# A change to a kernel

A Trainium2 kernel in raw Bass. Each change is traced through the code before it is run; then its result is given, and at the end why.

## The inputs

The reference program's inputs, by name, type and shape:

~~~text
x: float32 [128, 32, 128]
cond_1024: float32 [128, 128]
L0_cond_Wx: float32 [128, 128]
L0_cond_Wh: float32 [128, 128]
L0_cond_b: float32 [128]
L0_ffn_w_gate: float32 [384, 128]
L0_ffn_w_up: float32 [384, 128]
L0_ffn_w_down: float32 [128, 384]
~~~

## The kernel

This version passes the check below. Parts that the changes do not touch are left out, as marked.

~~~python
from contextlib import ExitStack
import concourse.bass as bass
from concourse import mybir
F32 = mybir.dt.float32
F32R = mybir.dt.float32r
ALU = mybir.AluOpType
ACT = mybir.ActivationFunctionType
AX = mybir.AxisListType
P = 128
EXACT = 11
GRID = 2.0 ** -19
GRID_BIAS = 1.5 * 2.0 ** 23 * GRID
COND_SCALE = 8.0
Q4 = 4
RING = 8
TANH_CLAMP = 7.99881172180175781
TANH_SMALL = 0.0004
TANH_NUM = [-2.76076847742355e-16, 2.00018790482477e-13, -8.60467152213735e-11,
            5.12229709037114e-08, 1.48572235717979e-05, 6.37261928875436e-04,
            4.89352455891786e-03]
TANH_DEN = [1.19825839466702e-06, 1.18534705686654e-04, 2.26843463243900e-03,
            4.89352518554385e-03]
ROUND_BIAS = 1.5 * 2.0 ** 23
SETUP_ZEROED = 8
SETUP_DONE = SETUP_ZEROED + 4 + 2 * 7 + 2 * 7 + 2
TAIL_OPS = 9 + 6 * 17 + 24
def exact_steps(nc, x_sb, hsT, ident, x, cond, Wx, Wh, b):
    with ExitStack() as ctx:
        def sb(name, shape, dt=F32):
            return ctx.enter_context(nc.sbuf_tensor(name, shape, dt))
        def psum(name, shape):
            return ctx.enter_context(nc.psum_tensor(name, shape, F32))
        def sem(name):
            return ctx.enter_context(nc.semaphore(name))
        products = [psum(f"products{i}", [P, 2, Q4, P]) for i in range(2)]
# ... lines 36 to 47 left out
        p1 = [sb(f"p1_{i}", [P, 2, Q4, P]) for i in range(2)]
        H = sb("H", [P, RING, 2, P])
        H_moved = sb("H_moved", [P, 2, P])
        A = sb("A", [P, 2, P])
        low = sb("low", [P, 2, P])
        r = sb("r", [P, 2, P])
        shift = [sb(f"shift{i}", [P, 2, P]) for i in range(2)]
        h_now = sb("h_now", [P, P])
        b_rows = sb("b_rows", [P, P])
        hscale = sb("hscale", [P, 1])
        spare = [EXACT + 1]
        def in_spare(shape):
            slots = 1
            for n in shape[1:-1]:
                slots *= n
            v = hsT[:, spare[0]:spare[0] + slots, :]
            spare[0] += slots
            assert spare[0] <= hsT.shape[1]
            if len(shape) == 2:
                return v.rearrange("p a n -> p (a n)")
            if len(shape) == 5:
                return v.rearrange("p (a b c) n -> p a b c n", a=shape[1], b=shape[2])
            return v
        z, zc, sq, small1 = (in_spare([P, P]) for _ in range(4))
        poly, prod, rsum, back = (in_spare([P, 2, P]) for _ in range(4))
        cross = in_spare([P, 2, 2, 2, P])
        sq_split = H[:, 1, :, :].bitcast(F32R)
        poly_split = H[:, 2:4, :, :].bitcast(F32R)
        coef = sb("coef", [P, 7, 2])
        small = sb("small", [P, P])
        w_piece = [H[:, 2 * c:2 * c + 2, :, :].bitcast(F32R).rearrange("p a b h -> p (a b) h") for c in range(2)]
        mask = sb("mask", [P, 32])
        x_in, cond_in, w_in, b_in = sem("x_in"), sem("cond_in"), sem("w_in"), sem("b_in")
        mask_ready = sem("mask_ready")
        setup_done = sem("setup_done")
        act_setup = sem("act_setup")
        split_ready = sem("split_ready")
        x_high = sem("x_high")
        x_low = sem("x_low")
# ... lines 87 to 99 left out
        tanh_op = sem("tanh_op")
        LINKS = P
        BLOCKS = LINKS // RING
        QUADS = LINKS // Q4
        CREDIT = RING
        SHIFTS = BLOCKS + 3
        block = ctx.enter_context(nc.Block())
        @block.sync
        def _(sp):
            sp.dma_start(x_sb[:, :, :], x).then_inc(x_in, 16)
            sp.dma_start(h_now[:, :], cond).then_inc(cond_in, 16)
            for c, W in enumerate((Wx, Wh)):
                for q in range(4):
                    sp.dma_start(p1[c][32 * q:32 * q + 32, 0, :, :],
                                 W.rearrange("(g j) h -> j g h", j=32)).then_inc(w_in, 16)
            sp.dma_start(b_rows[:, :], b.partition_broadcast(P)).then_inc(b_in, 16)
        @block.gpsimd
        def _(pool):
            nc.gpsimd.memset(mask[:, :], 0.0).then_inc(mask_ready, 1)
            nc.gpsimd.memset(ident[:, :], 0.0).then_inc(mask_ready, 1)
# ... lines 120 to 129 left out
            with pool.Fori(0, EXACT) as t:
                pool.wait_ge(x_high, t + 1)
                nc.gpsimd.tensor_tensor(x_now[:, :, :, 32:64], x_sb[:, bass.ds(t, 1), :]
                                        .rearrange("p t (g j) -> p g t j", j=32).broadcast_to([P, 4, 2, 32]),
                                        x_now[:, :, :, 0:32].bitcast(F32), ALU.subtract).then_inc(x_low, 1)
                pool.wait_ge(carried, 2 * CREDIT + t * (2 * LINKS))
                pool.wait_ge(shift_made, t * SHIFTS + 3)
                nc.gpsimd.tensor_tensor(H[:, RING - 1, :, :], shift[0][:, :, :], shift[0][:, :, :],
                                        ALU.add).then_inc(moved, 1)
                with pool.Fori(0, BLOCKS // 2) as i:
                    for half in range(2):
# ... lines 141 to 143 left out
                        nc.gpsimd.tensor_tensor(H_moved[:, :, :], H[:, RING - 1, :, :], shift[1 - half][:, :, :],
                                                ALU.add).then_inc(moved, 1)
                        for m in range(RING):
                            k = i * (2 * RING) + (half * RING + m)
# ... lines 148 to 154 left out
                            nc.gpsimd.tensor_tensor(
                                H[:, m, :, :], H_moved[:, :, :] if m == 0 else H[:, m - 1, :, :],
                                p1[m // Q4][:, :, m % Q4, :], ALU.add).then_inc(grid_sum, 1)
        @block.scalar
        def _(act):
            act.wait_ge(x_in, 16)
            act.wait_ge(setup_done, SETUP_DONE)
            with act.Fori(0, EXACT) as t:
                nc.scalar.copy(x_now[:, :, :, 0:32], x_sb[:, bass.ds(t, 1), :]
                               .rearrange("p t (g j) -> p g t j", j=32).broadcast_to([P, 4, 2, 32])).then_inc(x_high, 1)
                act.wait_ge(transposed, t + 1)
                for c in range(2):
# ... lines 167 to 173 left out
                with act.Fori(0, BLOCKS) as i:
                    for u in range(2):
                        act.wait_ge(p1_ready, t * QUADS + i * 2 + (u + 1))
                        act.wait_ge(grid_sum, t * LINKS + i * RING + (u * Q4 + Q4))
                        nc.scalar.copy(p1[u][:, :, :, :], products[u][:, :, :, :]).then_inc(p1_copied, 1)
            act.wait_ge(transposed, EXACT + 1)
            nc.scalar.copy(hsT[:, EXACT, :], state_T[:, 0:P]).then_inc(state_stored, 1)
        @block.tensor
        def _(pe):
            ones_quad = ones[:, :, :].broadcast_to([P, Q4, P])
            def transpose_state():
                nc.tensor.transpose(state_T[:, 0:P], h_now[:, :], ident[:, :]).then_inc(transposed, 1)
            pe.wait_ge(mask_ready, 7)
            pe.wait_ge(setup_done, SETUP_DONE)
            with pe.Fori(0, EXACT) as t:
                pe.wait_ge(split_ready, t + 1)
                pe.wait_ge(x_low, t + 1)
                for c, split in ((0, x_now), (1, h_split)):
                    for g in range(4):
                        nc.tensor.transpose(split_T[:, c, g, :],
                                            split[:, g, :, :].bitcast(F32).rearrange("p a b -> p (a b)"),
                                            ident[:, :])
                transpose_state()
                for g in range(4):
                    with pe.Fori(0, 4) as i:
                        pe.wait_ge(stationary_ready, t * 2 + 2)
                        for u in range(2):
                            pe.wait_ge(low_done, t * (2 * LINKS) + i * (2 * RING) + 2 * (g * 32 + u * Q4 + Q4))
                            for c in range(2):
                                out = products[u][:, c, :, :]
                                rhs = moving[c][:, g, bass.ds(i * RING + u * Q4, Q4), :]
                                nc.tensor.matmul(out, bias_in[:, :], ones_quad, start=True, stop=False)
                                nc.tensor.matmul(out, st_all[c][:, g, :], rhs, start=False, stop=False)
                                last = nc.tensor.matmul(out, bias_out[:, :], ones_quad, start=False, stop=True)
                            last.then_inc(p1_ready, 1)
                            pe.wait_ge(p1_copied, t * QUADS + i * 2 + (g * 8 + u + 1))
                            for c in range(2):
                                out = products[u][:, c, :, :]
                                rhs = moving[c][:, g, bass.ds(i * RING + u * Q4, Q4), :]
                                for st in (st_hh, st_hl, st_ll):
                                    last = nc.tensor.matmul(out, st[c][:, g, :], rhs, start=False,
                                                            stop=(st is st_ll), skip_group_check=True)
                            last.then_inc(p2_ready, 1)
            pe.wait_ge(split_ready, EXACT + 1)
            pe.wait_ge(state_stored, EXACT)
            transpose_state()
        @block.vector
        def _(dve):
            n_setup = [0]
            def setup(ins):
                n_setup[0] += 1
                ins.then_inc(setup_done, 1)
                dve.wait_ge(setup_done, n_setup[0])
            def f(ap):
                return ap.bitcast(F32)
            for c in range(2):
                for st in (st_hh, st_hl, st_ll):
# ... lines 231 to 243 left out
            for c in range(2):
                w = p1[c][:, 0, :, :]
                setup(nc.vector.tensor_copy(w_piece[c][:, :, :], w))
                for q in (1, 2):
                    s = slice(32 * q, 32 * q + 32)
                    setup(nc.vector.tensor_tensor(w_piece[c][s, :, :], w[s, :, :],
                                                  f(w_piece[c][s, :, :]), ALU.subtract))
                for g in range(4):
                    setup(nc.vector.tensor_tensor(
                        moving[c][:, g, :, :],
                        f(w_piece[c][:, g, :]).rearrange("p (a h) -> p a h", a=1).broadcast_to([P, 32, P]),
                        mask[:, :].rearrange("p (k a) -> p k a", a=1).broadcast_to([P, 32, P]), ALU.mult))
            dve.wait_ge(cond_in, 16)
            setup(nc.vector.tensor_scalar(h_now[:, :], h_now[:, :], 1.0 / COND_SCALE, None, ALU.mult))
            n_op = [0]
            now = [None]
            def op(ins):
                n_op[0] += 1
                ins.then_inc(tanh_op, 1)
                dve.wait_ge(tanh_op, now[0] * TAIL_OPS + n_op[0] if now[0] is not None else n_op[0])
            hv = h_now[:, :].rearrange("p (g a j) -> p g a j", a=1, j=32).broadcast_to([P, 4, 2, 32])
            h_hi, h_lo = h_split[:, :, :, 0:32], h_split[:, :, :, 32:64]
            setup(nc.vector.tensor_copy(h_hi, hv))
            nc.vector.tensor_tensor(h_lo, hv, f(h_hi), ALU.subtract) \
                .then_inc(split_ready, 1)
            assert n_setup[0] == SETUP_DONE
            nc.vector.memset(A[:, :, :], 0.0).then_inc(carried, 2 * CREDIT)
            nc.vector.memset(low[:, :, :], 0.0).then_inc(low_done, 2 * CREDIT)
            nc.vector.memset(r[:, :, :], 0.0).then_inc(grid_sum, CREDIT)
            dve.wait_ge(b_in, 16)
            with dve.Fori(0, EXACT) as t:
                now[0] = t
                n_op[0] = 0
                dve.wait_ge(carried, 2 * CREDIT + t * (2 * LINKS))
                dve.wait_ge(low_done, 2 * CREDIT + t * (2 * LINKS))
                nc.vector.memset(A[:, :, :], 0.0).then_inc(shift_made, 1)
                nc.vector.memset(shift[0][:, :, :], 0.0).then_inc(shift_made, 1)
                nc.vector.memset(shift[1][:, :, :], 0.0).then_inc(shift_made, 1)
                with dve.Fori(0, BLOCKS // 2) as i:
                    for half in range(2):
                        dve.wait_ge(shift_made, t * SHIFTS + i * 2 + (half + 3))
                        dve.wait_ge(carried, 2 * CREDIT + t * (2 * LINKS) + i * (4 * RING) + half * 2 * RING)
                        nc.vector.tensor_tensor(A[:, :, :], A[:, :, :], shift[1 - half][:, :, :],
                                                ALU.subtract).then_inc(shifted, 1)
                        dve.wait_ge(shifted, t * BLOCKS + i * 2 + (half + 1))
                        for m in range(RING):
# ... lines 290 to 292 left out
                            if m == Q4:
                                dve.wait_ge(carried, 2 * CREDIT + t * (2 * LINKS) + k * 2)
                                nc.vector.tensor_scalar(shift[half][:, :, :], A[:, :, :], GRID_BIAS, -GRID_BIAS,
                                                        ALU.add, ALU.add).then_inc(shift_made, 1)
                            for c in range(2):
                                if m:
                                    dve.wait_ge(carried, 2 * CREDIT + t * (2 * LINKS) + k * 2 + (c - 1))
                                nc.vector.tensor_tensor(low[:, c, :], A[:, c, :], products[m // Q4][:, c, m % Q4, :],
                                                        ALU.subtract).then_inc(low_done, 1)
                            dve.wait_ge(grid_sum, CREDIT + t * LINKS + k + 1)
                            for c in range(2):
                                dve.wait_ge(low_done, 2 * CREDIT + t * (2 * LINKS) + k * 2 + (c + 1))
                                nc.vector.tensor_tensor(r[:, c, :], H[:, m, c, :], low[:, c, :],
                                                        ALU.add).then_inc(rounded, 1)
                            for c in range(2):
                                dve.wait_ge(rounded, t * (2 * LINKS) + k * 2 + (c + 1))
                                nc.vector.tensor_tensor(A[:, c, :], r[:, c, :], H[:, m, c, :],
                                                        ALU.subtract).then_inc(carried, 1)
                dve.wait_ge(shift_made, t * SHIFTS + SHIFTS)
                op(nc.vector.tensor_tensor(zc[:, :], r[:, 0, :], b_rows[:, :], ALU.add))
                op(nc.vector.scalar_tensor_tensor(out=z[:, :], in0=r[:, 1, :], scalar=hscale[:, 0:1],
                                                  in1=zc[:, :], op0=ALU.mult, op1=ALU.add))
                op(nc.vector.memset(hscale[:, :], 1.0))
                op(nc.vector.tensor_scalar(zc[:, :], z[:, :], -TANH_CLAMP, TANH_CLAMP, ALU.max, ALU.min))
                op(nc.vector.tensor_tensor(sq[:, :], zc[:, :], zc[:, :], ALU.mult))
                def split(dst_hi, dst_lo, src):
                    op(nc.vector.tensor_copy(dst_hi, src))
                    op(nc.vector.tensor_tensor(dst_lo, src, f(dst_hi), ALU.subtract))
                split(sq_split[:, 0, :], sq_split[:, 1, :], sq[:, :])
                op(nc.vector.memset(poly[:, 0, :], TANH_NUM[0]))
                op(nc.vector.memset(poly[:, 1, :], TANH_DEN[0]))
                sq_b = sq[:, :].rearrange("p (a n) -> p a n", a=1)
                for j in range(1, 7):
                    lanes = 1 if j < 4 else 2
                    shape = [P, lanes, P]
                    v = poly[:, 0:lanes, :]
                    add = coef[:, j, 0:lanes].rearrange("p (a b) -> p a b", b=1).broadcast_to(shape)
                    split(poly_split[:, 0, 0:lanes, :], poly_split[:, 1, 0:lanes, :], v)
                    op(nc.vector.tensor_tensor(prod[:, 0:lanes, :], sq_b.broadcast_to(shape), v, ALU.mult))
                    op(nc.vector.tensor_tensor(rsum[:, 0:lanes, :], prod[:, 0:lanes, :], add, ALU.add))
                    op(nc.vector.tensor_tensor(back[:, 0:lanes, :], rsum[:, 0:lanes, :], add, ALU.subtract))
                    for s in range(2):
                        sp_ = f(sq_split[:, s, :]).rearrange("p (a n) -> p a n", a=1).broadcast_to(shape)
                        for u in range(2):
                            op(nc.vector.tensor_tensor(cross[:, s, u, 0:lanes, :], sp_,
                                                       f(poly_split[:, u, 0:lanes, :]), ALU.mult))
                    rest = cross[:, 0, 0, 0:lanes, :]
                    op(nc.vector.tensor_tensor(rest, rest, back[:, 0:lanes, :], ALU.subtract))
                    for s, u in ((0, 1), (1, 0), (1, 1)):
                        op(nc.vector.tensor_tensor(rest, rest, cross[:, s, u, 0:lanes, :], ALU.add))
                    op(nc.vector.tensor_tensor(back[:, 0:lanes, :], rsum[:, 0:lanes, :],
                                               back[:, 0:lanes, :], ALU.subtract))
                    op(nc.vector.tensor_tensor(back[:, 0:lanes, :], add, back[:, 0:lanes, :], ALU.subtract))
                    op(nc.vector.tensor_tensor(rest, rest, back[:, 0:lanes, :], ALU.add))
                    op(nc.vector.tensor_tensor(v, rsum[:, 0:lanes, :], rest, ALU.add))
                num, den, rcp, q0, rem = poly[:, 0, :], poly[:, 1, :], prod[:, 0, :], prod[:, 1, :], back[:, 0, :]
                op(nc.vector.tensor_tensor(num, zc[:, :], num, ALU.mult))
                op(nc.vector.reciprocal(rcp, den))
                op(nc.vector.tensor_tensor(q0, num, rcp, ALU.mult))
                split(poly_split[:, 0, 0, :], poly_split[:, 1, 0, :], q0)
                split(poly_split[:, 0, 1, :], poly_split[:, 1, 1, :], den)
                first = True
                for s in range(2):
                    for u in range(2):
                        op(nc.vector.tensor_tensor(back[:, 1, :], f(poly_split[:, s, 0, :]),
                                                   f(poly_split[:, u, 1, :]), ALU.mult))
                        op(nc.vector.tensor_tensor(rem, num if first else rem, back[:, 1, :], ALU.subtract))
                        first = False
                op(nc.vector.tensor_tensor(rem, rem, rcp, ALU.mult))
                op(nc.vector.tensor_scalar(small1[:, :], z[:, :], -TANH_SMALL, None, ALU.is_gt))
                op(nc.vector.scalar_tensor_tensor(out=small[:, :], in0=z[:, :], scalar=TANH_SMALL,
                                                  in1=small1[:, :], op0=ALU.is_lt, op1=ALU.mult))
                op(nc.vector.tensor_scalar(small1[:, :], small[:, :], -1.0, 1.0, ALU.mult, ALU.add))
                op(nc.vector.tensor_tensor(z[:, :], z[:, :], small[:, :], ALU.mult))
                op(nc.vector.tensor_tensor(q0, q0, rem, ALU.add))
                op(nc.vector.tensor_tensor(q0, q0, small1[:, :], ALU.mult))
                op(nc.vector.tensor_tensor(h_now[:, :], q0, z[:, :], ALU.add))
                op(nc.vector.tensor_copy(h_hi, hv))
                assert n_op[0] == TAIL_OPS, n_op[0]
                nc.vector.tensor_tensor(h_lo, hv, f(h_hi), ALU.subtract) \
                    .then_inc(split_ready, 1)
def rest(nc, x_sb, hsT, ident, Wx, Wh, b, w_gate, w_up, w_down, out):
    T = 32
    I = w_gate.shape[0]
    M = I // P
    TOK = T * P
    CH = 512
    NCH = TOK // CH
    QMAX = 32767.0
    with ExitStack() as ctx:
        def sb(name, shape, dt=F32):
            return ctx.enter_context(nc.sbuf_tensor(name, shape, dt))
        def psum(name, shape):
            return ctx.enter_context(nc.psum_tensor(name, shape, F32))
        def sem(name):
            return ctx.enter_context(nc.semaphore(name))
        REST = T - EXACT
# ... lines 390 to 431 left out
        XG = (REST + 3) // 4
        tokens = hsT[:, 1:T + 1, :].rearrange("p t n -> p (t n)")
        HS, UP, GATE, GS, O = range(5)
        @block.sync
        def _(sp):
            sp.dma_start(wx[:, :], Wx).then_inc(w_in, 16)
            sp.dma_start(wh[:, :], Wh).then_inc(w_in, 16)
            sp.dma_start(b_col[:, :], b.rearrange("(h a) -> h a", a=1)).then_inc(w_in, 16)
            sp.dma_start(w_raw[:, 0, :, :], w_up.rearrange("(m o) i -> o m i", o=P)).then_inc(wd_in, 16)
            sp.dma_start(w_raw[:, 1, :, :], w_gate.rearrange("(m o) i -> o m i", o=P)).then_inc(wd_in, 16)
            sp.dma_start(w_raw[:, 2, :, :], w_down.rearrange("o (m i) -> o m i", i=P)).then_inc(wd_in, 16)
            for c in range(NCH):
                sp.wait_ge(summed, c + 1)
                sp.dma_start(out[:, 4 * c:4 * c + 4, :], x_sb[:, 4 * c:4 * c + 4, :]).then_inc(stored, 16)
            sp.wait_ge(stored, 16 * NCH)
        @block.tensor
        def _(pe):
            for j in range(XG):
                if j >= 2:
                    pe.wait_ge(turned_out, j - 1)
                for u in range(min(4, REST - 4 * j)):
                    last = nc.tensor.transpose(t_ps[j % 2][:, u * P:(u + 1) * P],
                                               x_sb[:, EXACT + 4 * j + u, :], ident[:, :])
                last.then_inc(turned, 1)
            pe.wait_ge(w_in, 48)
            pe.wait_ge(turned_out, XG)
            with pe.Fori(0, REST) as t:
                pe.wait_ge(state_ready, t + 1)
                nc.tensor.matmul(z_ps[:, 0:P], wx[:, :], xT[:, bass.ds(t, 1), :], start=True, stop=False)
                nc.tensor.matmul(z_ps[:, 0:P], wh[:, :], hsT[:, bass.ds(t + EXACT, 1), :],
                                 start=False, stop=True).then_inc(z_ready, 1)
            pe.wait_ge(w_ready, 1)
            for j in range(3):
                if XG + j >= 2:
                    pe.wait_ge(turned_out, XG + j - 1)
                for m in range(M):
                    last = nc.tensor.transpose(t_ps[(XG + j) % 2][:, m * P:(m + 1) * P],
                                               w_raw[:, j, m, :], ident[:, :])
                last.then_inc(turned, 1)
            pe.wait_ge(turned_out, XG + 3)
            n = 0
            for c in range(NCH):
                pe.wait_ge(h_quantised, c + 1)
                for j in range(2):
                    for m in range(M):
                        if n >= 4:
                            pe.wait_ge(y_copied, n - 3)
                        nc.tensor.matmul(y_ps[n % 4][:, :], wT[:, j, m, :], tokens[:, c * CH:(c + 1) * CH],
                                         start=True, stop=True).then_inc(y_ready, 1)
                        n += 1
            for c in range(NCH):
                pe.wait_ge(o_quantised, c + 1)
                if c >= 4:
                    pe.wait_ge(summed, c - 3)
                for u in range(4):
                    for m in range(M):
# ... lines 488 to 491 left out
        @block.scalar
        def _(act):
            act.wait_ge(w_in, 48)
            nc.scalar.copy(b_use[:, :], b_col[:, :]).then_inc(state_ready, 1)
# ... lines 496 to 513 left out
        @block.gpsimd
        def _(pool):
            for i, n in ((HS, 1), (UP, 2), (GATE, 2), (GS, 2 + M + 1), (O, 2 + M + 2)):
                pool.wait_ge(peak_ready, n)
                nc.gpsimd.partition_all_reduce(peak_all[:, i:i + 1], peak[:, i:i + 1], P,
                                               bass.bass_isa.ReduceOp.absmax).then_inc(peak_shared, 1)
        @block.vector
        def _(dve):
            n_op = [0]
            def op(ins):
                n_op[0] += 1
                ins.then_inc(v_op, 1)
                dve.wait_ge(v_op, n_op[0])
            for j in range(XG):
                dve.wait_ge(turned, j + 1)
# ... lines 529 to 540 left out
            op(nc.vector.tensor_scalar(wb, wb, -8.0, 7.0, ALU.max, ALU.min))
            nc.vector.tensor_tensor(wb, wb, per_w[1], ALU.mult).then_inc(w_ready, 1)
            for j in range(3):
                dve.wait_ge(turned, XG + j + 1)
                nc.vector.tensor_copy(wT[:, j, :, :].rearrange("p m o -> p (m o)"),
                                      t_ps[(XG + j) % 2][:, 0:M * P]).then_inc(turned_out, 1)
            def scales(i, n):
                dve.wait_ge(peak_shared, n)
                op(nc.vector.tensor_scalar(scale[:, i:i + 1], peak_all[:, i:i + 1], 1.0 / QMAX, 1e-12,
                                           ALU.mult, ALU.max))
                op(nc.vector.reciprocal(inv[:, i:i + 1], scale[:, i:i + 1]))
            def quantise(v, i, done=None, by=1):
                op(nc.vector.tensor_scalar(v, v, inv[:, i:i + 1], ROUND_BIAS, ALU.mult, ALU.add))
                last = nc.vector.tensor_scalar(v, v, ROUND_BIAS, scale[:, i:i + 1], ALU.subtract, ALU.mult)
                if done is None:
                    op(last)
                else:
                    last.then_inc(done, by)
            dve.wait_ge(state_ready, REST + 1)
            nc.vector.tensor_reduce(peak[:, HS:HS + 1], tokens, AX.X, ALU.max,
                                    apply_absolute_value=True).then_inc(peak_ready, 1)
            scales(HS, 1)
            for c in range(NCH):
                quantise(tokens[:, c * CH:(c + 1) * CH], HS, h_quantised)
            for n in range(2 * M * NCH):
# ... lines 566 to 569 left out
                nc.vector.tensor_reduce(amax[:, UP + j, at:at + 1], y, AX.X, ALU.max,
                                        apply_absolute_value=True).then_inc(y_peaked, 1)
            dve.wait_ge(y_peaked, 2 * M * NCH)
            op(nc.vector.tensor_reduce(peak[:, UP:UP + 1], amax[:, UP, 0:M * NCH], AX.X, ALU.max))
            nc.vector.tensor_reduce(peak[:, GATE:GATE + 1], amax[:, GATE, 0:M * NCH], AX.X,
                                    ALU.max).then_inc(peak_ready, 1)
            scales(UP, 2)
            scales(GATE, 3)
# ... lines 578 to 580 left out
            for m in range(M):
# ... lines 582 to 588 left out
                nc.vector.tensor_reduce(amax[:, GS, m:m + 1], g, AX.X, ALU.max,
                                        apply_absolute_value=True).then_inc(peak_ready, 1)
            dve.wait_ge(peak_ready, 2 + M)
            nc.vector.tensor_reduce(peak[:, GS:GS + 1], amax[:, GS, 0:M], AX.X, ALU.max).then_inc(peak_ready, 1)
            scales(GS, 4)
            for m in range(M):
                quantise(gate[:, m, :], GS)
                op(nc.vector.tensor_tensor(up[:, m, :], gate[:, m, :], up[:, m, :], ALU.mult))
                op(nc.vector.tensor_reduce(amax[:, O, m:m + 1], up[:, m, :], AX.X, ALU.max,
                                           apply_absolute_value=True))
            nc.vector.tensor_reduce(peak[:, O:O + 1], amax[:, O, 0:M], AX.X, ALU.max).then_inc(peak_ready, 1)
            scales(O, 5)
            for c in range(NCH):
                quantise(up[:, :, c * CH:(c + 1) * CH], O, o_quantised)
            for c in range(NCH):
                dve.wait_ge(down_ready, c + 1)
                xv = x_sb[:, 4 * c:4 * c + 4, :].rearrange("p t d -> p (t d)")
                nc.vector.tensor_tensor(xv, xv, y_ps[c % 4][:, :], ALU.add).then_inc(summed, 1)
def build(nc, x, cond, Wx, Wh, b, w_gate, w_up, w_down, out):
    with ExitStack() as ctx:
        x_sb = ctx.enter_context(nc.sbuf_tensor("x_sb", [P, 32, P], F32))
        hsT = ctx.enter_context(nc.sbuf_tensor("hsT", [P, 33, P], F32))
        ident = ctx.enter_context(nc.sbuf_tensor("ident", [P, P], F32))
        exact_steps(nc, x_sb, hsT, ident, x, cond, Wx, Wh, b)
        rest(nc, x_sb, hsT, ident, Wx, Wh, b, w_gate, w_up, w_down, out)
def kernel(x, cond_1024, L0_cond_Wx, L0_cond_Wh, L0_cond_b, L0_ffn_w_gate, L0_ffn_w_up, L0_ffn_w_down):
    import numpy as np
    import concourse.bacc as bacc
    from concourse.bass_utils import run_bass_kernel_spmd
    nc = bacc.Bacc("TRN2", target_bir_lowering=False, num_devices=1)
    given = dict(x=x, cond=cond_1024, Wx=L0_cond_Wx, Wh=L0_cond_Wh, b=L0_cond_b, w_gate=L0_ffn_w_gate,
                 w_up=L0_ffn_w_up, w_down=L0_ffn_w_down)
    arrays = {f"in_{k}": np.ascontiguousarray(v) for k, v in given.items()}
    ins = [nc.dram_tensor(k, v.shape, F32, kind="ExternalInput").ap() for k, v in arrays.items()]
    out = nc.dram_tensor("out", arrays["in_x"].shape, F32, kind="ExternalOutput").ap()
    build(nc, *ins, out)
    return run_bass_kernel_spmd(nc, [arrays], core_ids=[0]).results[0]["out"]
~~~

## The check

Each version is built for the chip and then run in the instruction-level simulator with its race detector on. The run must end, and the outputs must be finite and agree with the reference within bounds. A version can fail by a data race, a semaphore race, a deadlock, NaN or inf, wrong values, a read of memory that it has not written, or a refusal by the build. The simulator fills memory that was never written with NaN and refuses most reads of bytes that still belong to an earlier tile. The race detector takes semaphore waits and drains, with what follows from them, as order. Queue order serves between TensorE's matmuls and transposes, except in the row-tile case below; on another engine it does not order a compute instruction's write after an earlier compute instruction's read, whatever the distance. It also counts as data races, when nothing orders them, two engines on one PSUM bank and 32-partition quadrant, reads included; two matmuls from different row tiles of one tiling mode into one bank and quadrant; and two Pool instructions in which different Q7 cores both read or both write the same 16 partitions, the cores being counted from each operand's start partition. A wait on an engine's compute instruction covers its earlier compute instructions. Most reads of SBUF or PSUM bytes last written under another tensor's name are refused, padding included.

## Change 1, to the kernel above

~~~diff
--- before.py
+++ after.py
@@ -1,4 +1,6 @@
+import math
 from contextlib import ExitStack
+import numpy as np
 import concourse.bass as bass
 from concourse import mybir
 F32 = mybir.dt.float32
@@ -23,7 +25,13 @@
 ROUND_BIAS = 1.5 * 2.0 ** 23
 SETUP_ZEROED = 8
 SETUP_DONE = SETUP_ZEROED + 4 + 2 * 7 + 2 * 7 + 2
-TAIL_OPS = 9 + 6 * 17 + 24
+HALF = P // 2
+def top_bits(v):
+    m, e = math.frexp(v)
+    return math.ldexp(round(m * 4096), e - 12)
+NUM0 = float(np.float32(TANH_NUM[0]))
+NUM0_PARTS = (top_bits(NUM0), NUM0 - top_bits(NUM0))
+TAIL_PAIRS = 10 + 5 + 2 * 11 + 12 + 2 * 14 + 18
 def exact_steps(nc, x_sb, hsT, ident, x, cond, Wx, Wh, b):
     with ExitStack() as ctx:
         def sb(name, shape, dt=F32):
@@ -54,27 +62,23 @@
         shift = [sb(f"shift{i}", [P, 2, P]) for i in range(2)]
         h_now = sb("h_now", [P, P])
         b_rows = sb("b_rows", [P, P])
-        hscale = sb("hscale", [P, 1])
+        hscale = sb("hscale", [P, 2])
         spare = [EXACT + 1]
         def in_spare(shape):
-            slots = 1
-            for n in shape[1:-1]:
-                slots *= n
-            v = hsT[:, spare[0]:spare[0] + slots, :]
+            slots = math.prod(shape[1:]) // P
+            v = hsT[:, spare[0]:spare[0] + slots, :].rearrange("p a n -> p (a n)")
             spare[0] += slots
             assert spare[0] <= hsT.shape[1]
-            if len(shape) == 2:
-                return v.rearrange("p a n -> p (a n)")
-            if len(shape) == 5:
-                return v.rearrange("p (a b c) n -> p a b c n", a=shape[1], b=shape[2])
-            return v
-        z, zc, sq, small1 = (in_spare([P, P]) for _ in range(4))
-        poly, prod, rsum, back = (in_spare([P, 2, P]) for _ in range(4))
-        cross = in_spare([P, 2, 2, 2, P])
-        sq_split = H[:, 1, :, :].bitcast(F32R)
-        poly_split = H[:, 2:4, :, :].bitcast(F32R)
+            if len(shape) == 4:
+                return v.rearrange("p (a b n) -> p a b n", a=shape[1], b=shape[2])
+            return v.rearrange("p (a b c d n) -> p a b c d n", a=shape[1], b=shape[2], c=shape[3], d=shape[4])
+        sq, small, poly, prod, rsum, back = (in_spare([P, 2, 2, HALF]) for _ in range(6))
+        cross = in_spare([P, 2, 2, 2, 2, HALF])
+        sq_split, poly_split = (H[:, k:k + 2, :, :].bitcast(F32R).rearrange("p a s (l n) -> p a s l n", l=2)
+                                for k in (1, 3))
+        err = H[:, 5, :, :].rearrange("p a (l n) -> p a l n", l=2)
+        z, zc = H[:, 6, 0, :], H[:, 6, 1, :]
         coef = sb("coef", [P, 7, 2])
-        small = sb("small", [P, P])
         w_piece = [H[:, 2 * c:2 * c + 2, :, :].bitcast(F32R).rearrange("p a b h -> p (a b) h") for c in range(2)]
         mask = sb("mask", [P, 32])
         x_in, cond_in, w_in, b_in = sem("x_in"), sem("cond_in"), sem("w_in"), sem("b_in")
@@ -186,7 +190,7 @@
             pe.wait_ge(mask_ready, 7)
             pe.wait_ge(setup_done, SETUP_DONE)
             with pe.Fori(0, EXACT) as t:
-                pe.wait_ge(split_ready, t + 1)
+                pe.wait_ge(split_ready, t * 2 + 2)
                 pe.wait_ge(x_low, t + 1)
                 for c, split in ((0, x_now), (1, h_split)):
                     for g in range(4):
@@ -214,7 +218,7 @@
                                     last = nc.tensor.matmul(out, st[c][:, g, :], rhs, start=False,
                                                             stop=(st is st_ll), skip_group_check=True)
                             last.then_inc(p2_ready, 1)
-            pe.wait_ge(split_ready, EXACT + 1)
+            pe.wait_ge(split_ready, 2 * EXACT + 2)
             pe.wait_ge(state_stored, EXACT)
             transpose_state()
         @block.vector
@@ -257,15 +261,40 @@
             setup(nc.vector.tensor_scalar(h_now[:, :], h_now[:, :], 1.0 / COND_SCALE, None, ALU.mult))
             n_op = [0]
             now = [None]
-            def op(ins):
+            cols = [slice(HALF * c, HALF * c + HALF) for c in range(2)]
+            def op(make, behind=0):
+                for c in range(2):
+                    if n_op[0] > behind:
+                        dve.wait_ge(tanh_op, now[0] * (2 * TAIL_PAIRS) + 2 * (n_op[0] - behind) + (c - 1))
+                    make(c).then_inc(tanh_op, 1)
                 n_op[0] += 1
-                ins.then_inc(tanh_op, 1)
-                dve.wait_ge(tanh_op, now[0] * TAIL_OPS + n_op[0] if now[0] is not None else n_op[0])
+            def twice(v):
+                return v.rearrange("p (a n) -> p a n", a=1).broadcast_to([P, 2, HALF])
+            def parts(v, c, lanes, axis):
+                w = f(v[:, c, :, 0:lanes, :]).rearrange("p s a n -> p s (a n)")
+                w = w.rearrange("p (a s) n -> p a s n", a=1) if axis == 1 else w.rearrange("p s (a n) -> p s a n", a=1)
+                return w.broadcast_to([P, 2, 2, lanes * HALF])
+            def rest_sums(lanes, two_sum=None):
+                total = [cross[:, c, 0, 0, 0:lanes, :] for c in range(2)]
+                sum_in = (lambda v: op(lambda c: nc.vector.tensor_tensor(total[c], total[c], v(c), ALU.add),
+                                       behind=0 if two_sum is None else 1))
+                op(lambda c: nc.vector.tensor_tensor(total[c], total[c], back[:, c, 0:lanes, :], ALU.subtract))
+                if two_sum is not None:
+                    op(lambda c: nc.vector.tensor_tensor(err[:, c, :, :], rsum[:, c, :, :], back[:, c, :, :],
+                                                         ALU.subtract), behind=1)
+                sum_in(lambda c: cross[:, c, 0, 1, 0:lanes, :])
+                if two_sum is not None:
+                    op(lambda c: nc.vector.tensor_tensor(err[:, c, :, :], two_sum, err[:, c, :, :],
+                                                         ALU.subtract), behind=1)
+                sum_in(lambda c: cross[:, c, 1, 0, 0:lanes, :])
+                op(lambda c: nc.vector.tensor_tensor(total[c], total[c], cross[:, c, 1, 1, 0:lanes, :], ALU.add))
+                if two_sum is not None:
+                    op(lambda c: nc.vector.tensor_tensor(total[c], total[c], err[:, c, :, :], ALU.add))
             hv = h_now[:, :].rearrange("p (g a j) -> p g a j", a=1, j=32).broadcast_to([P, 4, 2, 32])
             h_hi, h_lo = h_split[:, :, :, 0:32], h_split[:, :, :, 32:64]
             setup(nc.vector.tensor_copy(h_hi, hv))
             nc.vector.tensor_tensor(h_lo, hv, f(h_hi), ALU.subtract) \
-                .then_inc(split_ready, 1)
+                .then_inc(split_ready, 2)
             assert n_setup[0] == SETUP_DONE
             nc.vector.memset(A[:, :, :], 0.0).then_inc(carried, 2 * CREDIT)
             nc.vector.memset(low[:, :, :], 0.0).then_inc(low_done, 2 * CREDIT)
@@ -309,68 +338,86 @@
                                 nc.vector.tensor_tensor(A[:, c, :], r[:, c, :], H[:, m, c, :],
                                                         ALU.subtract).then_inc(carried, 1)
                 dve.wait_ge(shift_made, t * SHIFTS + SHIFTS)
-                op(nc.vector.tensor_tensor(zc[:, :], r[:, 0, :], b_rows[:, :], ALU.add))
-                op(nc.vector.scalar_tensor_tensor(out=z[:, :], in0=r[:, 1, :], scalar=hscale[:, 0:1],
-                                                  in1=zc[:, :], op0=ALU.mult, op1=ALU.add))
-                op(nc.vector.memset(hscale[:, :], 1.0))
-                op(nc.vector.tensor_scalar(zc[:, :], z[:, :], -TANH_CLAMP, TANH_CLAMP, ALU.max, ALU.min))
-                op(nc.vector.tensor_tensor(sq[:, :], zc[:, :], zc[:, :], ALU.mult))
-                def split(dst_hi, dst_lo, src):
-                    op(nc.vector.tensor_copy(dst_hi, src))
-                    op(nc.vector.tensor_tensor(dst_lo, src, f(dst_hi), ALU.subtract))
-                split(sq_split[:, 0, :], sq_split[:, 1, :], sq[:, :])
-                op(nc.vector.memset(poly[:, 0, :], TANH_NUM[0]))
-                op(nc.vector.memset(poly[:, 1, :], TANH_DEN[0]))
-                sq_b = sq[:, :].rearrange("p (a n) -> p a n", a=1)
-                for j in range(1, 7):
+                n_op[0] = 0
+                op(lambda c: nc.vector.tensor_tensor(zc[:, cols[c]], r[:, 0, cols[c]], b_rows[:, cols[c]], ALU.add))
+                op(lambda c: nc.vector.scalar_tensor_tensor(
+                    out=z[:, cols[c]], in0=r[:, 1, cols[c]], scalar=hscale[:, c:c + 1], in1=zc[:, cols[c]],
+                    op0=ALU.mult, op1=ALU.add))
+                op(lambda c: nc.vector.memset(hscale[:, c:c + 1], 1.0))
+                op(lambda c: nc.vector.tensor_scalar(zc[:, cols[c]], z[:, cols[c]], -TANH_CLAMP, TANH_CLAMP,
+                                                     ALU.max, ALU.min), behind=1)
+                op(lambda c: nc.vector.tensor_tensor(sq[:, c, :, :], twice(zc[:, cols[c]]), twice(zc[:, cols[c]]),
+                                                     ALU.mult))
+                op(lambda c: nc.vector.tensor_copy(sq_split[:, c, 0, :, :], sq[:, c, :, :]))
+                op(lambda c: nc.vector.tensor_scalar(prod[:, c, 0, :], sq[:, c, 0, :], TANH_NUM[0], None, ALU.mult),
+                   behind=1)
+                op(lambda c: nc.vector.tensor_tensor(sq_split[:, c, 1, :, :], sq[:, c, :, :],
+                                                     f(sq_split[:, c, 0, :, :]), ALU.subtract), behind=1)
+                op(lambda c: nc.vector.tensor_scalar(back[:, c, 0, :], prod[:, c, 0, :], TANH_NUM[1], -TANH_NUM[1],
+                                                     ALU.add, ALU.add), behind=1)
+                for u in range(2):
+                    op(lambda c, u=u: nc.vector.tensor_scalar(cross[:, c, :, u, 0, :], f(sq_split[:, c, :, 0, :]),
+                                                              NUM0_PARTS[u], None, ALU.mult), behind=1)
+                rest_sums(1)
+                op(lambda c: nc.vector.scalar_tensor_tensor(out=poly[:, c, 0, :], in0=prod[:, c, 0, :],
+                                                            scalar=TANH_NUM[1], in1=cross[:, c, 0, 0, 0, :],
+                                                            op0=ALU.add, op1=ALU.add))
+                for j in range(2, 7):
                     lanes = 1 if j < 4 else 2
-                    shape = [P, lanes, P]
-                    v = poly[:, 0:lanes, :]
-                    add = coef[:, j, 0:lanes].rearrange("p (a b) -> p a b", b=1).broadcast_to(shape)
-                    split(poly_split[:, 0, 0:lanes, :], poly_split[:, 1, 0:lanes, :], v)
-                    op(nc.vector.tensor_tensor(prod[:, 0:lanes, :], sq_b.broadcast_to(shape), v, ALU.mult))
-                    op(nc.vector.tensor_tensor(rsum[:, 0:lanes, :], prod[:, 0:lanes, :], add, ALU.add))
-                    op(nc.vector.tensor_tensor(back[:, 0:lanes, :], rsum[:, 0:lanes, :], add, ALU.subtract))
-                    for s in range(2):
-                        sp_ = f(sq_split[:, s, :]).rearrange("p (a n) -> p a n", a=1).broadcast_to(shape)
-                        for u in range(2):
-                            op(nc.vector.tensor_tensor(cross[:, s, u, 0:lanes, :], sp_,
-                                                       f(poly_split[:, u, 0:lanes, :]), ALU.mult))
-                    rest = cross[:, 0, 0, 0:lanes, :]
-                    op(nc.vector.tensor_tensor(rest, rest, back[:, 0:lanes, :], ALU.subtract))
-                    for s, u in ((0, 1), (1, 0), (1, 1)):
-                        op(nc.vector.tensor_tensor(rest, rest, cross[:, s, u, 0:lanes, :], ALU.add))
-                    op(nc.vector.tensor_tensor(back[:, 0:lanes, :], rsum[:, 0:lanes, :],
-                                               back[:, 0:lanes, :], ALU.subtract))
-                    op(nc.vector.tensor_tensor(back[:, 0:lanes, :], add, back[:, 0:lanes, :], ALU.subtract))
-                    op(nc.vector.tensor_tensor(rest, rest, back[:, 0:lanes, :], ALU.add))
-                    op(nc.vector.tensor_tensor(v, rsum[:, 0:lanes, :], rest, ALU.add))
-                num, den, rcp, q0, rem = poly[:, 0, :], poly[:, 1, :], prod[:, 0, :], prod[:, 1, :], back[:, 0, :]
-                op(nc.vector.tensor_tensor(num, zc[:, :], num, ALU.mult))
-                op(nc.vector.reciprocal(rcp, den))
-                op(nc.vector.tensor_tensor(q0, num, rcp, ALU.mult))
-                split(poly_split[:, 0, 0, :], poly_split[:, 1, 0, :], q0)
-                split(poly_split[:, 0, 1, :], poly_split[:, 1, 1, :], den)
-                first = True
-                for s in range(2):
-                    for u in range(2):
-                        op(nc.vector.tensor_tensor(back[:, 1, :], f(poly_split[:, s, 0, :]),
-                                                   f(poly_split[:, u, 1, :]), ALU.mult))
-                        op(nc.vector.tensor_tensor(rem, num if first else rem, back[:, 1, :], ALU.subtract))
-                        first = False
-                op(nc.vector.tensor_tensor(rem, rem, rcp, ALU.mult))
-                op(nc.vector.tensor_scalar(small1[:, :], z[:, :], -TANH_SMALL, None, ALU.is_gt))
-                op(nc.vector.scalar_tensor_tensor(out=small[:, :], in0=z[:, :], scalar=TANH_SMALL,
-                                                  in1=small1[:, :], op0=ALU.is_lt, op1=ALU.mult))
-                op(nc.vector.tensor_scalar(small1[:, :], small[:, :], -1.0, 1.0, ALU.mult, ALU.add))
-                op(nc.vector.tensor_tensor(z[:, :], z[:, :], small[:, :], ALU.mult))
-                op(nc.vector.tensor_tensor(q0, q0, rem, ALU.add))
-                op(nc.vector.tensor_tensor(q0, q0, small1[:, :], ALU.mult))
-                op(nc.vector.tensor_tensor(h_now[:, :], q0, z[:, :], ALU.add))
-                op(nc.vector.tensor_copy(h_hi, hv))
-                assert n_op[0] == TAIL_OPS, n_op[0]
-                nc.vector.tensor_tensor(h_lo, hv, f(h_hi), ALU.subtract) \
-                    .then_inc(split_ready, 1)
+                    if j == 4:
+                        op(lambda c: nc.vector.memset(poly[:, c, 1, :], TANH_DEN[0]))
+                    v = [poly[:, c, 0:lanes, :] for c in range(2)]
+                    add = coef[:, j, 0:lanes].rearrange("p (a b) -> p a b", b=1).broadcast_to([P, lanes, HALF])
+                    op(lambda c: nc.vector.tensor_copy(poly_split[:, c, 0, 0:lanes, :], v[c]))
+                    op(lambda c: nc.vector.tensor_tensor(prod[:, c, 0:lanes, :], sq[:, c, 0:lanes, :], v[c],
+                                                         ALU.mult), behind=1)
+                    op(lambda c: nc.vector.tensor_tensor(poly_split[:, c, 1, 0:lanes, :], v[c],
+                                                         f(poly_split[:, c, 0, 0:lanes, :]), ALU.subtract), behind=1)
+                    op(lambda c: nc.vector.tensor_tensor(rsum[:, c, 0:lanes, :], prod[:, c, 0:lanes, :], add,
+                                                         ALU.add), behind=1)
+                    op(lambda c: nc.vector.tensor_tensor(
+                        cross[:, c, :, :, 0:lanes, :].rearrange("p s u a n -> p s u (a n)") if lanes == 2
+                        else cross[:, c, :, :, 0, :],
+                        parts(sq_split, c, lanes, 2), parts(poly_split, c, lanes, 1), ALU.mult), behind=1)
+                    op(lambda c: nc.vector.tensor_tensor(back[:, c, 0:lanes, :], rsum[:, c, 0:lanes, :], add,
+                                                         ALU.subtract), behind=1)
+                    rest_sums(lanes, two_sum=add if j > 4 else None)
+                    op(lambda c: nc.vector.tensor_tensor(v[c], rsum[:, c, 0:lanes, :], cross[:, c, 0, 0, 0:lanes, :],
+                                                         ALU.add))
+                op(lambda c: nc.vector.reciprocal(prod[:, c, 1, :], poly[:, c, 1, :]))
+                op(lambda c: nc.vector.tensor_tensor(prod[:, c, 0, :], zc[:, cols[c]], poly[:, c, 0, :], ALU.mult),
+                   behind=1)
+                op(lambda c: nc.vector.tensor_tensor(poly[:, c, 0, :], prod[:, c, 0, :], prod[:, c, 1, :], ALU.mult))
+                op(lambda c: nc.vector.scalar_tensor_tensor(out=small[:, c, 0, :], in0=z[:, cols[c]], scalar=-1.0,
+                                                            in1=z[:, cols[c]], op0=ALU.mult, op1=ALU.max), behind=1)
+                op(lambda c: nc.vector.tensor_copy(poly_split[:, c, 0, :, :], poly[:, c, :, :]), behind=1)
+                op(lambda c: nc.vector.scalar_tensor_tensor(out=small[:, c, 1, :], in0=small[:, c, 0, :],
+                                                            scalar=TANH_SMALL, in1=z[:, cols[c]],
+                                                            op0=ALU.is_lt, op1=ALU.mult), behind=1)
+                op(lambda c: nc.vector.tensor_tensor(poly_split[:, c, 1, :, :], poly[:, c, :, :],
+                                                     f(poly_split[:, c, 0, :, :]), ALU.subtract), behind=1)
+                op(lambda c: nc.vector.tensor_tensor(
+                    cross[:, c, :, :, 0, :],
+                    f(poly_split[:, c, :, 0, :]).rearrange("p s (u n) -> p s u n", u=1)
+                    .broadcast_to([P, 2, 2, HALF]),
+                    f(poly_split[:, c, :, 1, :]).rearrange("p (s u) n -> p s u n", s=1)
+                    .broadcast_to([P, 2, 2, HALF]), ALU.mult))
+                for n, (s, u) in enumerate(((0, 0), (0, 1), (1, 0), (1, 1))):
+                    op(lambda c, n=n, s=s, u=u: nc.vector.tensor_tensor(
+                        back[:, c, 0, :], back[:, c, 0, :] if n else prod[:, c, 0, :], cross[:, c, s, u, 0, :],
+                        ALU.subtract))
+                op(lambda c: nc.vector.tensor_tensor(back[:, c, 0, :], back[:, c, 0, :], prod[:, c, 1, :], ALU.mult))
+                op(lambda c: nc.vector.tensor_tensor(back[:, c, 1, :], poly[:, c, 0, :], back[:, c, 0, :], ALU.add))
+                op(lambda c: nc.vector.scalar_tensor_tensor(out=back[:, c, 1, :], in0=small[:, c, 0, :],
+                                                            scalar=TANH_SMALL, in1=back[:, c, 1, :],
+                                                            op0=ALU.is_ge, op1=ALU.mult))
+                op(lambda c: nc.vector.tensor_tensor(h_now[:, cols[c]], back[:, c, 1, :], small[:, c, 1, :], ALU.add))
+                op(lambda c: nc.vector.tensor_copy(h_hi[:, 2 * c:2 * c + 2], hv[:, 2 * c:2 * c + 2]))
+                assert n_op[0] == TAIL_PAIRS, n_op[0]
+                for c in range(2):
+                    dve.wait_ge(tanh_op, t * (2 * TAIL_PAIRS) + 2 * TAIL_PAIRS + (c - 1))
+                    nc.vector.tensor_tensor(h_lo[:, 2 * c:2 * c + 2], hv[:, 2 * c:2 * c + 2],
+                                            f(h_hi[:, 2 * c:2 * c + 2]), ALU.subtract).then_inc(split_ready, 1)
 def rest(nc, x_sb, hsT, ident, Wx, Wh, b, w_gate, w_up, w_down, out):
     T = 32
     I = w_gate.shape[0]
~~~

### Trace

1. Diff in order.
 - Imports `math` and `np`. `TAIL_OPS` becomes `TAIL_PAIRS`; `HALF`, `top_bits` and `NUM0_PARTS` are new.
 - `hscale` grows to [P, 2]. `in_spare` is rewritten over `hsT` slots 12 and up. `z`, `zc`, `err` and the splits lie in `H` slots 1 to 6; `small` moves into `hsT`.
 - PE waits on `split_ready` become `t * 2 + 2` and `2 * EXACT + 2`; the initial increment becomes 2.
 - `op` issues two half-column instructions with one `tanh_op` increment each, and waits `behind` pairs back. `twice`, `parts` and `rest_sums` are new.
 - The tail is rewritten in pairs; the final `h_lo` is split in two.

2. Spare space. A [P,2,2,64] view takes 256 // 128 = 2 slots, six of them 12. `cross` has 1024 elements, so 8 slots. 12 + 12 + 8 = 32, and `hsT` has 33. Slot 11, written by ScalarE, is outside. SBUF use falls by about 504 bytes per partition.

3. Pair count. Head: zc, z, hscale, clamp, sq, hi, prod, lo, back, two cross, four from `rest_sums(1)`, poly: 16 (pairs 0 to 15). j = 2, 3: 6 + 4 + 1 = 11 each. j = 4: a memset more, 12. j = 5, 6: three extra, 14 each. End: reciprocal, prod, poly, abs, copy, small, lo, cross, four subtractions, mult, add, select, h_now, copy: 17. The sum is 16 + 22 + 12 + 28 + 17 = 95. The constant is 10 + 5 + 22 + 12 + 28 + 18 = 95, so the assert holds.

4. Wait arithmetic. Pair n, column half c, waits for base + 2(n - behind) + c - 1. With behind 0 and c = 0 that is 2n - 1, the c = 0 instruction of pair n - 1; with c = 1 it is 2n, its c = 1 instruction. With behind 1 it reaches pair n - 2. Each trip adds 190 increments, matching `2 * TAIL_PAIRS`; trip 10 starts at base 1900. The race detector takes semaphore waits and drains, with what follows from them, as order, and no explicit drain stands here, so each behind=1 needs its producer at least two pairs back.

5. Head. Is clamp (3) behind its source? It reads z of pair 1; the wait is 3 or 4, exactly pair 1, which also read the zc it overwrites. prod (6) reads sq (4). lo (7) reads hi (5). back (8) reads prod (6). cross u=0 (9) reads hi (5) and lo (7). cross u=1 (10) reaches pair 8. All are reached. Pair 11 waits for 10, and pair 15 for 14. hscale memset (2) waits on z (1), its reader.

6. Middle trip, j = 2, pairs 16 to 26. Copy 16 waits for 15. prod 17 needs poly 15. lo 18 needs 16. rsum 19 needs 17. cross 20 needs 18, and the old cross readers ended at 15. back 21 needs 19. Pair 22 waits for 21. Additions 23 to 25 use behind 0. v, pair 26, follows 25. Overwriting v is safe since its readers 16, 17 and 18 are done. For j = 4 the memset of lane 1 is followed by a copy with behind 0, so lane 1 is complete before its read.

7. Does the interleaved two-sum at j = 5, 6 let `total` race? Let s be the first subtraction. err1 (s+1) needs back (s-1), reached. sum (s+2) needs s. err2 (s+3) needs s+1. sum (s+4) needs s+2. s+5 waits for s+4, and s+6 for s+5, which also covers err2. Every link lands exactly on its producer.

8. End, pairs 78 to 94. reciprocal 78 waits for 77; prod0 (79) needs 77; q0 (80) waits for 79, the reader of the old poly. abs 81 has old inputs. Copy 82 needs q0 (80). small1 (83) needs 81. lo 84 needs 82. cross 85 has behind 0. The numerator stays in prod0 while q0 takes poly0, so pair 86 subtracts from the right value. Copy 94 waits for 93. The last `h_lo` waits for 189 and 190, its own half of pair 94.

9. H reuse: can zc, written into H[:,6,1] with no `tanh_op` wait at n = 0, overtake an m = 6 read? At m = 7 DVE waits `carried` up to k*2, covering both A writes of m = 6 and the earlier r reads. The Pool read of slot 6 is the m = 7 add, covered by the `grid_sum` wait for k = 127. r is ready through the `rounded` waits. Slot 7, read by the last A pair, is untouched. Pool next writes H after `shift_made` reaches t*SHIFTS + 3, incremented by DVE after the tail; a wait covers earlier instructions. Closed.

10. Shapes. `parts` gives sq as [P,s,1,n] and poly as [P,1,u,n], both broadcast to [P,2,2,n], matching `cross[:, c, s, u]`; three free dimensions remain. With lanes = 1 only lane 0 of `poly_split` is read, so no unwritten lane is met. Columns 0:64 are g 0 and 1, matching `2 * c:2 * c + 2`. All operands are SBUF starting at partition 0, so no quadrant mismatch arises.

11. split_ready: 2 at the start, then 4 after trip 0, and 24 after trip 10; the PE waits are 2, 4, ..., 22, then 24. Both halves are required each time. The lines left out might also wait on it; that cannot be decided here.

12. Values: is the dropped error term needed for j < 5? It vanishes when |add| >= |prod|. With sq at most 64: j=1, 1.8e-14 against 2e-13; j=2, about 1.3e-11 against 8.6e-11; j=3, 5.5e-9 against 5.1e-8; j=4, 3.3e-6 against 1.5e-5, and the denominator 7.7e-5 against 1.2e-4. At j=5 it could fail, and the term is kept there. `top_bits` keeps 12 bits and leaves at most 12, so the split products stay exact if the f32r split has that width. The select by |z| equals the former two comparisons, apart from the sign of zero.

13. The `hscale` fill is in lines left out. The printed widening gives it a second column that trip 0 reads; a fill of `[:, :]`, as the removed tail memset wrote, would cover it, but the line is not printed.

14. Weighing: no printed access lacks an order, counts agree, and the arithmetic is preserved. The riskiest new access is the unwaited zc write into H slot 6, closed by the m = 7 waits on `carried` and `grid_sum`. Remaining doubt lies in the unprinted fill and unprinted waiters. The forecast is a pass.

Verdict before the run: it passes the check (chance of passing: 86 in 100).

### Result

The version passed the check.

## Why change 1 passed

A near version failed with a data race:

~~~text
RaceCondition: Single-core race (core 0)
READ(H) without proper synchronization with prior op WRITE(H) which is DVE instruction #1018, but this READ is only synchronized with DVE instructions through #1016.
Prior Instruction I-2147 : DVE TensorTensor wait:S[tanh_op]>=R[DVE_tmp_2144] out=[dt.float32r@H_set+896:[[2048, 128], [1, 128]]] in=[dt.float32@hsT_set+2048:[[4224, 128], [1, 128]], dt.float32@H_set+768:[[2048, 128], [1, 128]]] op=AluOpType.subtract  update:S[tanh_op]++1
[cut]
~~~

From that version to this one:

~~~diff
--- before.py
+++ after.py
@@ -402,5 +402,5 @@
                     .broadcast_to([P, 2, 2, HALF]),
                     f(poly_split[:, c, :, 1, :]).rearrange("p (s u) n -> p s u n", s=1)
-                    .broadcast_to([P, 2, 2, HALF]), ALU.mult), behind=1)
+                    .broadcast_to([P, 2, 2, HALF]), ALU.mult))
                 for n, (s, u) in enumerate(((0, 0), (0, 1), (1, 0), (1, 1))):
                     op(lambda c, n=n, s=s, u=u: nc.vector.tensor_tensor(
~~~

The place that the near version breaks is the `cross` product after the quotient split. The pairs count from 0, so `poly_split[:, c, 1, :, :]` is written in pair 84 and read in pair 85, with no pair between them. The passing line ends `.broadcast_to([P, 2, 2, HALF]), ALU.mult))`, so `behind` is 0. Its c = 0 half waits for base + 2·85 − 1 = 169, which is pair 84's own c = 0 increment.

The near version had `behind=1`. The same half then waits for 2·84 − 1 = 167, the c = 0 half of pair 83. The message agrees: the write is #1018, and the read is covered only through #1016. The write's output `H_set+896` is slot 3 (768) plus 128, the low part for c = 0. Its first input, `hsT_set+2048`, is slot 16, where `poly` starts. The printed part does not name the reader; the one changed line makes it the pair 85 product.

The deciding rule is the detector's, from the check and the message: a Vector read after write needs a wait that reaches the write, or an explicit drain. The Trainium skill's Vector engine page also says that the DRAIN does not make a same-engine read-after-write safe, but measured one intervening op as removing the staleness. Here pair 84's c = 1 half intervenes, so harm on a chip from the near version is unproven and not run.

The trace in hindsight. The forecast was right. Step 4 set the test, each `behind=1` needing its producer at least two pairs back, and step 8 applied it: lo is 84 and "cross 85 has behind 0". Step 14 ranked the `zc` write into `H` as riskiest, while the near version broke at pair 85.

Step 2 is false in "falls by about 504 bytes": removing `small` frees 512 and `hscale` adds 4, so 508. The pair sum 95, the waits 189 and 190, and `split_ready` 24 recount correctly.

Steps 11 and 13 rested on left-out lines; the pass settles in the simulator that `hscale` column 1 is filled and that no unprinted waiter breaks. Step 12 assumed the float32r split width; the pass shows only values within bounds.

To carry over. When Vector waits are loosened to reach one pair further back, list each instruction's producers by pair number, and check that an instruction reading the immediately preceding pair keeps the full wait for its own half.
